# A change to a kernel

A Trainium2 kernel in raw Bass for eight cores. Each change is traced through the code before it is run; then its result is given, and at the end why.

## The kernel

This version passes the check below. Parts that the changes do not touch are left out, as marked.

~~~python
from contextlib import ExitStack
import concourse.bass as bass
from concourse import mybir
ALU = mybir.AluOpType
ACT = mybir.ActivationFunctionType
AX = mybir.AxisListType
F32 = mybir.dt.float32
F32R = mybir.dt.float32r
CORES, L, D, H, E, C = 8, 224, 512, 16, 4, 750
HD = D // H
T = L // 2
QT = L // T
KC = D // 128
M = KC
R = 128 // HD
# ... lines 16 to 23 left out
NPV = 2
SPLIT_ROWS = 3 * HD
DMA = 16
class BankRing:
# ... lines 28 to 30 left out
        self.ready = new_sem(f"{name}_bank_ready")
        self.free = [new_sem(f"{name}_bank_free{i}") for i in range(NA)]
    def bank(self, job):
        return self.tiles[self.at[job] % NA]
    def freed(self, job):
        return self.free[self.at[job] % NA]
def take_bank(pe, ring, job):
    if ring.at[job] >= NA:
        pe.wait_ge(ring.freed(job), ring.at[job] // NA)
def wait_done(eng, ring, job):
    eng.wait_ge(ring.ready, ring.at[job] + 1)
def wait_read(eng, ring, job):
    eng.wait_ge(ring.freed(job), ring.at[job] // NA + 1)
class Chain:
    def __init__(self, eng, sem):
        self.eng, self.sem, self.k = eng, sem, 0
    def link(self, ins):
        self.k += 1
        ins.then_inc(self.sem, 1)
        self.eng.wait_ge(self.sem, self.k)
# ... lines 51 to 58 left out
        self.loaded = s("loaded")
# ... lines 60 to 70 left out
        self.p_used = s("p_used")
        self.pv_free = s("pv_free")
        self.dve_chain = s("dve_chain")
        self.o_ready = s("o_ready")
# ... lines 75 to 87 left out
        mm = pe.matmul(o, a, b, start=(i == 0), stop=(i == len(products) - 1))
    return mm
def pe_channels(pe, ring, job, j, w, xnt, tiles=range(2)):
# ... lines 91 to 94 left out
        mm = pe_products(pe, ring.bank(job)[:, c * L:(c + 1) * L],
                         [([part[:, k, m * 128:(m + 1) * 128] for part in w], [part[:, k, :] for part in xnt])
                          for k in range(KC)])
# ... lines 98 to 113 left out
    job = (p * R + r) * (M // 2) + j
# ... lines 115 to 130 left out
def pe_value_products(pe, g, bank, r, t, ones, v, p, with_sums=True):
# ... lines 132 to 179 left out
def dve_rstd(dve, g, chain, c, n=1):
# ... lines 181 to 183 left out
    dve.tensor_scalar(c.veps[:], c.mean_var[:, :, 1], EPS, None, ALU.add).then_inc(g.root_in, 1)
# ... lines 185 to 196 left out
    job = (p * R + r) * (M // 2) + j
# ... lines 198 to 205 left out
def dve_residual(dve, chain, ring, stage, c):
    for q in range(QT):
        job = f"{stage}.out{q}"
        wait_done(dve, ring, job)
        dve.tensor_tensor(c.x_sb[:, q, :], c.x_sb[:, q, :], ring.bank(job)[0:T, :], ALU.add
                          ).then_inc(ring.freed(job), 1)
# ... lines 212 to 214 left out
def dve_norm_groups(dve, g, chain, pv, recip, weighted, o_sb, factors, ahead_of):
    o_chain = Chain(dve, g.o_ready)
    for p in range(g.passes):
        for r in range(R):
# ... lines 219 to 221 left out
            dve.wait_ge(g.p_used, (group + 1) * g.kt + g.slots)
            chain.link(dve.reciprocal(recip[:], bank[:, L:2 * L]))
            o = o_sb[:, r, :]
            dve.scalar_tensor_tensor(out=weighted[:] if p else o, in0=recip[:], scalar=factors[p],
                                     in1=bank[:, 0:L], op0=ALU.mult, op1=ALU.mult).then_inc(g.pv_free, 1)
# ... lines 227 to 229 left out
def dve_norm_split(dve, g, n, chain, o_chain, pv, recip, weighted, o_split, ahead_of):
    for r in range(R):
        bank = pv[r % NPV]
        ahead_of(r)
        dve.wait_ge(g.p_used, n * g.tiles + ((r + 1) * g.kt + g.slots))
        spans = [slice(0, L)] if r < R - 1 else [slice(q * T, (q + 1) * T) for q in range(QT)]
        for span in spans:
            high, low = o_split[:, 0, r, span], o_split[:, 1, r, span]
# ... lines 238 to 252 left out
def load_stack(eng, ready, r, stack, high, low, high_blocks, low_block):
    src = slice(HD * r, HD * (r + 1))
    for block in high_blocks:
        eng.dma_start(stack[HD * block:HD * (block + 1), r, :, :].bitcast(F32), high[src, :, :].bitcast(F32)
                      ).then_inc(ready, DMA)
    eng.dma_start(stack[HD * low_block:HD * (low_block + 1), r, :, :].bitcast(F32), low[src, :, :].bitcast(F32)
                  ).then_inc(ready, DMA)
Q_BLOCKS, K_BLOCKS = ((0, 2), 1), ((0, 1), 2)
WEIGHT_ORDER = [(0, 0), (0, 1), (0, 2), (1, 0), (1, 1), (1, 2), (0, 3), (2, 0), (2, 1),
                (2, 2), (3, 0), (3, 1), (1, 3), (3, 2), (2, 3), (3, 3)]
OUT_WEIGHT = 3
RAW_SLOTS = (3, 4, 0, 1, 2)
RAWS = len(RAW_SLOTS)
# ... lines 266 to 268 left out
def raw_landed(j):
    return DMA * sum(raw_parts(k) for k in range(j % RAWS, j + 1, RAWS))
class Common:
    def __init__(self, nc, ctx):
        def sb(name, shape, dt=F32):
            return ctx.enter_context(nc.sbuf_tensor(name, shape, dt))
        self.bank = [ctx.enter_context(nc.psum_tensor(f"bank{i}", [128, 512], F32)) for i in range(NA)]
        self.st_all = ctx.enter_context(nc.psum_tensor("st", [128, 2 * NST, 512], F32))
        self.st = [self.st_all[:, 2 * i:2 * i + 2, :] for i in range(NST)]
        self.pv = [ctx.enter_context(nc.psum_tensor(f"pv{i}", [128, 512], F32)) for i in range(NPV)]
# ... lines 279 to 283 left out
        self.inv = sb("inv", [T, QT])
        self.rstd = sb("rstd", [T, QT])
# ... lines 286 to 295 stand in the diff
        def new_sem(name):
            return ctx.enter_context(nc.semaphore(name))
# ... lines 298 to 300 left out
        along_scores = ["x.k0", "x.k1", "x.rk0", "x.k2", "x.rk1", "x.k3", "x.rk2", "x.k4"]
# ... lines 302 to 306 left out
        order = (["a.xnt0", "a.xnt1"] + split_a + values_a + along_scores + at_turn
# ... lines 308 to 312 left out
        ring = BankRing(c.bank, order, new_sem, "ax")
# ... lines 314 to 334 left out
        last_divided = new_sem("x_last_divided")
# ... lines 336 to 345 left out
        recip, weighted = sb("recip", [128, L]), sb("weighted", [128, L])
# ... lines 347 to 349 left out
        dist = sb("a_dist", [T, QT, L])
# ... lines 351 to 354 left out
        ctx_sb, rot = sb("x_ctx", [128, KC, C]), sb("x_rot", [128, 128])
        with ExitStack() as early_scope:
            w_halves = [[sb(f"a_w_{half}{i}", [128, KC, D], F32R, early_scope) for half in ("high", "low")]
                        for i in range(2)]
            xnt_parts = [sb(f"a_xnt_{half}", [128, KC, L], F32R, early_scope) for half in ("high", "low")]
        p_sb = sb("p", [128, a.slots, M, L])
        k_raw, k_high = sb("x_k_raw", [128, M, C]), sb("x_k_high", [128, M, C], F32R)
        cos, sin = sb("x_cos", [128, C]), sb("x_sin", [128, C])
        with ExitStack() as self_scope:
            high = {name: sb(f"a_{name}_high", [128, M, L], F32R, self_scope) for name in names_a}
            low = {name: sb(f"a_{name}_low", [128, M, L], F32R, self_scope) for name in names_a}
# ... lines 366 to 406 left out
        for i in range(R * group_tiles):
            x_order.append(("tile", i))
            left = jobs_x - first_mixed
            jobs = [("job", first_mixed + k) for k in range(i * left // mixed_tiles, (i + 1) * left // mixed_tiles)
                    if i < mixed_tiles]
            pair = [("pair", i // 2 - 2)] * (i >= 4 and i % 2 == 0)
# ... lines 413 to 416 left out
        x_order += [("pair", R * group_tiles // 2 - 2), ("values", R * group_tiles - 1)]
# ... lines 418 to 423 left out
        with nc.Block() as block:
            @block.sync
            def _(sp):
                def load(to, source, sem):
                    sp.dma_start(to, source).then_inc(sem, DMA)
# ... lines 429 to 431 left out
                load(knobs[:, 1:2], decay.partition_broadcast(128), knobs_loaded)
                load(a_w["q"], a_weights["q"], a_w_loaded["q"])
                load(a_w["ks"], a_weights["ks"], a_w_loaded["ks"])
                load(dist[:], dist_in, dist_loaded)
                for name in ("kl", "vs", "vl"):
                    load(a_w[name], a_weights[name], a_w_loaded[name])
# ... lines 438 to 443 stand in the diff
                    load(k_stacks[p][row:row + 1, :, :, :].rearrange("o r m n -> o (r m) n").bitcast(F32),
                         one_row[:, 0:L].unsqueeze(1).broadcast_to([1, R * M, L]), a_rows_set)
                wait_read(sp, ring, "a.ks1")
                for r in range(R):
                    load_stack(sp, a.stack_ready[r], r, q_stack, high["q"], low["q"], *Q_BLOCKS)
                    load_stack(sp, a.stack_ready[r], r, k_stacks[0], high["ks"], low["ks"], *K_BLOCKS)
                wait_done(sp, ring, values_a[-1])
# ... lines 451 to 453 left out
                wait_done(sp, ring, "a.kl1")
# ... lines 455 to 457 left out
                sp.wait_ge(a.p_used, a.tiles + a.slots)
# ... lines 459 to 461 left out
                sp.wait_ge(low_ready, len(context_keys))
                for r in range(R):
                    load_stack(sp, x.stack_ready[r], r, k_stack, k_high, k_raw, *K_BLOCKS)
                sp.wait_ge(q_low_ready, len(turned_queries))
                for r in range(R):
                    load_stack(sp, x.stack_ready[r], r, q_stack, q_high, q_raw, *Q_BLOCKS)
                for r in range(R):
                    wait_read(sp, ring, f"x.max{r}")
                    sp.dma_start(q_stack[x.max_row:x.max_row + 1, r, :, :].bitcast(F32),
                                 max_row[0:M, r % 2, :].bitcast(F32)).then_inc(x.max_in_stack, DMA)
                    for i in ((), (0,), (1,), (2, 3))[r]:
                        wait_done(sp, ring, along_x[-1])
                        load_expert_weight(sp, c, e_weights, i)
            @block.gpsimd
            def _(pool):
# ... lines 477 to 485 left out
                def cosines(job):
                    raw, _, cos_j, _, _ = rotated(job)
                    wait_done(pool, ring, job)
                    pool.tensor_tensor(raw, raw, cos_j, ALU.mult).then_inc(cos_ready, 1)
                def split_sum(job):
                    raw, high_part, _, _, _ = rotated(job)
                    done = turned.index(job) + 1
                    pool.wait_ge(summed, done)
                    pool.tensor_copy(high_part, raw).then_inc(x.high_ready, 1)
                    pool.wait_ge(x.high_ready, done)
                    pool.tensor_tensor(raw, raw, high_part.bitcast(F32), ALU.subtract).then_inc(low_ready, 1)
# ... lines 497 to 503 left out
                for k in range(x_pairs):
# ... lines 505 to 507 left out
                    pool.tensor_tensor(pair_space[k % len(pair_space)][0:CK], p_x[2 * k % x.slots][0:CK],
                                       p_x[(2 * k + 1) % x.slots][0:CK], ALU.add).then_inc(pair_added, 1)
            @block.scalar
            def _(act):
                act.sem_inc(a.exp_done, NST)
                def evacuate(job):
# ... lines 514 to 534 left out
                    act.copy(to, source).then_inc(ring.freed(job), 1)
# ... lines 536 to 540 left out
                def round_behind(job):
                    if job in split_behind:
                        name = split_behind[job]
                        act.wait_ge(a_w_loaded[name], DMA)
                        act.copy(a_w_parts[name][0][:], a_w[name]).then_inc(a_w_rounded, 1)
                evacuate_all(["a.xnt0", "a.xnt1"])
                wait_read(act, ring, "a.xnt1")
                act.copy(xnt_parts[0][:], xnt).then_inc(xnt_rounded, 1)
# ... lines 549 to 564 left out
                for job in turned_queries:
                    raw, high_part, _, _, _ = rotated(job)
# ... lines 567 to 580 left out
            def _(dve):
# ... lines 582 to 591 left out
                def rotate(job):
                    j = turned.index(job)
                    raw, _, _, _, size = rotated(job)
# ... lines 595 to 672 left out
                for i, job in enumerate(turned_queries):
                    raw, high_part, _, _, _ = rotated(job)
# ... lines 675 to 684 left out
                def divide(group):
                    dve.wait_ge(x.o_ready, len(halves) * (group + 1))
                    dve.tensor_tensor(o_sb[:, group, :], recip[:], c.pv[group % NPV][:, 0:L], ALU.mult
                                      ).then_inc(x.pv_free, 1)
# ... lines 689 to 714 left out
            def _(pe):
                pe.sem_inc(a.p_used, a.slots)
                pe.sem_inc(x.p_used, x.slots)
                def step(job, k):
# ... lines 719 to 729 left out
                    if job[2] == "r" and job[3] == "q":
# ... lines 731 to 733 left out
                        last = True
                    elif job[2] == "r":
                        mm = pe.matmul(bank[:, 0:HALF], rot[:], k_raw[:, j // 2, (j % 2) * HALF:(j % 2 + 1) * HALF],
                                       start=True, stop=True)
                        last = True
                    elif job[2] == "k":
                        m, part = j // 2, slice((j % 2) * HALF, (j % 2 + 1) * HALF)
                        last = k == KC - 1
                        mm = pe.matmul(bank[:, 0:HALF], x_w["k"][:, k, m * 128:(m + 1) * 128], ctx_sb[:, k, part],
                                       start=(k == 0), stop=last)
                    else:
                        last = k == KC - 1
# ... lines 746 to 760 left out
                for job in split_a:
# ... lines 762 to 765 left out
                    else:
                        pe.wait_ge(xnt_split, 1)
                        pe.wait_ge(a_w_split, split_weights.index(name) + 1)
                        pe_channels(pe, ring, job, j, a_w_parts[name], xnt_parts)
                for job in values_a:
                    name, j = job[2:-1], int(job[-1])
                    pe.wait_ge(a_w_split, split_weights.index(name) + 1)
# ... lines 773 to 789 left out
                pe.wait_ge(a.o_ready, R)
# ... lines 791 to 812 left out
                def turn(r):
                    pe.wait_ge(x.score_read, (r + 1) * group_jobs)
                    take_bank(pe, ring, f"x.max{r}")
                    for q in range(QT):
                        mm = pe.transpose(ring.bank(f"x.max{r}")[0:M, q * T:(q + 1) * T],
                                          c.neg_max[:, 0, q, M * r:M * (r + 1)], c.ident[0:T, 0:T])
                    mm.then_inc(ring.ready, 1)
                def score_tile(i):
                    r, t = divmod(i, group_tiles)
                    if t == 0:
                        pe.wait_ge(x.max_in_stack, DMA * (r + 1))
                    if i == 0:
                        pe.wait_ge(x.score_read, first_mixed - 1)
                    elif i <= mixed_tiles:
                        pe.wait_ge(x.exp_done, i)
                    elif i == mixed_tiles + 1:
                        pe.wait_ge(x.score_read, jobs_x)
                    else:
                        pe.wait_ge(x.exp_done, i - 1)
                    for m in range(M):
                        mm = pe.matmul(c.st[tile_slot(i)][0:CK, m // 2, (m % 2) * L:(m % 2 + 1) * L],
                                       k_stack[0:x.rows[0], r, m, t * CK:(t + 1) * CK], q_stack[0:x.rows[0], r, m, :],
                                       start=True, stop=True)
                    mm.then_inc(x.st_ready, 1)
                def value_tile(i):
                    r, t = divmod(i, group_tiles)
                    pe.wait_ge(x.exp_done, i + 1)
                    if t == 0 and r >= NPV:
                        pe.wait_ge(x.pv_free, r - 1)
                    pe_value_products(pe, x, c.pv[r % NPV], r, t, c.ones, v, p_x[i % x.slots], i // 2 >= x_pairs)
# ... lines 843 to 864 left out
                for q in range(QT):
                    pe.wait_ge(last_divided, q + 1)
                    pe_output(pe, ring, f"x.out{q}", q, [x_w["out"]], [o_sb])
def load_expert_weight(eng, c, weights, j):
    e, i = WEIGHT_ORDER[j]
    slot = j % RAWS
    to, sem = c.w[:, RAW_SLOTS[slot], :, :], c.raw_loaded[slot]
    if i != OUT_WEIGHT:
        eng.dma_start(to, weights[i][e, :, :, :]).then_inc(sem, DMA)
        return
# ... lines 875 to 881 stand in the diff
        def new_sem(name):
            return ctx.enter_context(nc.semaphore(f"e_{name}"))
        last = E - 1
        pairs = M // 2
        turns = QT * pairs
# ... lines 887 to 900 stand in the diff
        split_high, split = new_sem("split_high"), new_sem("split")
        logits_ready, logits_read = new_sem("logits_ready"), new_sem("logits_read")
# ... lines 903 to 906 left out
        w_rounded, w_ready = new_sem("w_rounded"), new_sem("w_ready")
        qk_ready, bo_added, stored = new_sem("qk_ready"), new_sem("bo_added"), new_sem("stored")
# ... lines 909 to 915 stand in the diff
        raw = sb("raw", [128, KC, L])
        xn = sb("xn", [T, QT, D])
        qk = {name: sb(name, [128, 2, M, L]) for name in "qk"}
        v = sb("v", [T, 2, QT, D])
        p_sb = sb("p", [128, slots, R, 2, L])
        o_split = sb("o_split", [128, 2, M, L], F32R)
        recip = sb("recip", [128, L])
# ... lines 923 to 929 stand in the diff
        top, total, above = (sb(name, [T, QT]) for name in ("top", "total", "above"))
        mask = sb("mask", [T, E, QT])
        one = sb("one", [T, 128])
        ones_row, diagonals = sb("ones_row", [T, 128], F32R), sb("diagonals", [T, E, QT, T], F32R)
        mask_row = sb("mask_row", [128, E, L], F32R)
# ... lines 935 to 938 left out
            return ap.rearrange("p e t -> p t e")
        def over_tokens(ap):
# ... lines 941 to 946 stand in the diff
                sp.dma_start(router_w_sb[:], router_w).then_inc(router_loaded, DMA)
                sp.dma_start(router_bias[:], router_b.partition_broadcast(T)).then_inc(router_loaded, DMA)
# ... lines 949 to 955 stand in the diff
                    load_expert_weight(sp, c, weights, j)
                for q in range(QT):
                    wait_read(sp, ring, f"{last}.out{q}")
                    sp.dma_start(out[q], c.x_sb[:, q, :]).then_inc(stored, DMA)
                sp.wait_ge(stored, QT * DMA)
            @block.gpsimd
# ... lines 962 to 968 stand in the diff
            @block.scalar
            def _(act):
                def round_weight(e, i):
                    j = WEIGHT_ORDER.index((e, i))
                    if e > 0:
                        wait_done(act, ring, f"{e - 1}." + ("q1", "k1", "v1", "out1")[i])
                    act.wait_ge(c.raw_loaded[j % RAWS], raw_landed(j))
                    act.copy(w_high[:, i], c.w[:, RAW_SLOTS[j % RAWS], :, :]).then_inc(w_rounded, 1)
                def channels(job):
                    e, name, j = int(job[0]), job[2], int(job[3])
                    wait_done(act, ring, job)
                    for a in range(2):
                        m = 2 * j + a
                        ins = act.activation(qk[name][:, e % 2, m, :], ring.bank(job)[:, a * L:(a + 1) * L],
                                             ACT.Identity, bias=bias[name][:, e, m:m + 1])
# ... lines 984 to 989 stand in the diff
                    if n >= slots:
                        act.wait_ge(p_used, 2 * (n - slots + 1))
                    act.activation(p_sb[0:T, n % slots].rearrange("p r a n -> p r (a n)"), c.st_all[0:T, :, 0:2 * L],
                                   ACT.Exp, bias=mask[:, e, i % QT:i % QT + 1], scale=scale).then_inc(exp_done, 1)
                round_weight(0, 0)
                st = c.st[0][:, :, 0:2 * L]
                act.wait_ge(turned, 1)
                act.copy(halves_of_banks(raw[:]), st).then_inc(raw_ready, 1)
                act.copy(halves_of_banks(xnt[:, 0, :, :]), st).then_inc(split_high, 1)
                round_weight(0, 1)
# ... lines 1000 to 1006 stand in the diff
                channels("0.k0")
                channels("0.k1")
                round_weight(1, 1)
                for i in range(2):
                    act.wait_ge(mask_spread, i + 1)
                    act.copy(mask_row[:, 2 * i:2 * i + 2, :].rearrange("p e n -> p (e n)"), c.pv[i][:, 0:2 * L]
                             ).then_inc(mask_copied, 1)
# ... lines 1014 to 1035 stand in the diff
                for q in range(QT):
                    ins = dve.tensor_scalar(xn[:, q, :], c.x_sb[:, q, :], c.mean_var[:, q, 0:1], c.rstd[:, q:q + 1],
                                            ALU.subtract, ALU.mult)
                ins.then_inc(normed, 1)
                chain.link(dve.tensor_reduce(pick32[:], c.ident[:].rearrange("p (r d) -> p d r", r=R), AX.X, ALU.add))
                dve.tensor_copy(picks[:], pick32[:, 0:M].unsqueeze(2).broadcast_to([128, M, T])).then_inc(picks_set, 1)
                dve.wait_ge(split_high, 1)
                dve.tensor_tensor(halves_of_banks(xnt[:, 1, :, :]), c.st[0][:, :, 0:2 * L],
                                  halves_of_banks(xnt[:, 0, :, :]).bitcast(F32), ALU.subtract).then_inc(split, 1)
# ... lines 1045 to 1048 left out
                for q in range(QT):
                    ins = dve.tensor_tensor(logits[:, :, q:q + 1], c.pv[1][0:T, q * E:(q + 1) * E].unsqueeze(2),
# ... lines 1051 to 1054 left out
                dve.tensor_tensor(shifted[:], logits[:], over_tokens(top[:]), ALU.subtract).then_inc(shifted_ready, 1)
# ... lines 1056 to 1064 left out
                dve.tensor_scalar(mask[:], rank[:], MASKED, -MASKED, ALU.mult, ALU.add).then_inc(mask_ready, 1)
                dve.wait_ge(mask_ready, 1)
                dve.tensor_tensor(diagonals[:].rearrange("p e q n -> p (e q) n"),
                                  c.ident[0:T, 0:T].unsqueeze(1).broadcast_to([T, E * QT, T]),
                                  mask[:].rearrange("p e q -> p (e q)").unsqueeze(2).broadcast_to([T, E * QT, T]),
                                  ALU.mult).then_inc(diagonal_ready, 1)
                dve.wait_ge(probs_ready, 1)
                chain.link(dve.tensor_reduce(total[:], per_token(probs[:]), AX.X, ALU.add))
# ... lines 1073 to 1079 stand in the diff
                    dve.tensor_reduce(neg_max[:, q, :, 2 * pair:2 * pair + 2],
                                      c.st_all[0:T, :, 0:2 * L].rearrange("p r (a n) -> p r a n", a=2),
                                      AX.X, ALU.max, negate=True).then_inc(score_read, 1)
# ... lines 1083 to 1102 stand in the diff
                                             op0=ALU.mult, op1=ALU.add).then_inc(ring.freed(job), 1)
                def divide(e, m):
                    bank = c.pv[m % NPV]
                    high, low = o_split[:, 0, m, :], o_split[:, 1, m, :]
                    pair, a = divmod(m, 2)
# ... lines 1108 to 1139 stand in the diff
            def _(pe):
# ... lines 1141 to 1146 stand in the diff
                    e, what, j = int(job[0]), job[2:-1], int(job[-1])
                    wait_weight(e, ["q", "k", "v", "out"].index(what))
# ... lines 1149 to 1155 stand in the diff
                def scores(e, j):
                    pair, q = divmod(j, QT)
                    n = turns * e + j
                    if j == 0:
                        pe.wait_ge(qk_ready, len(early) * (e + 1))
                        for job in early[1::2]:
                            wait_read(pe, ring, f"{e}.{job}")
                        if e:
                            pe.wait_ge(exp_done, n)
                    else:
                        pe.wait_ge(score_read, n)
                    for a in range(2):
                        m = 2 * pair + a
                        for r in range(R):
                            pe.matmul(c.st_all[0:T, r, a * L:(a + 1) * L],
                                      qk["q"][rows_of(r), e % 2, m, q * T:(q + 1) * T],
                                      qk["k"][rows_of(r), e % 2, m, :], start=True, stop=False)
                        for r in range(R):
                            mm = pe.matmul(c.st_all[0:T, r, a * L:(a + 1) * L], picks[rows_of(r), 0, :],
                                           mask_row[rows_of(r), e, :], start=False, stop=True)
                    mm.then_inc(score_ready, 1)
                def turn(e, pair):
                    pe.wait_ge(score_read, turns * e + QT * (pair + 1))
                    if pair:
                        pe.wait_ge(max_copied, pairs * e + pair)
                    elif e:
                        pe.wait_ge(o_ready, M * e - 1)
                    for q in range(QT):
                        mm = pe.transpose(c.pv[0][:, q * T:(q + 1) * T], neg_max[:, q].rearrange("p r d -> p (r d)"),
                                          c.ident[0:T, 0:T])
                    mm.then_inc(max_turned, 1)
                def score_tile(e, i):
                    pair, t = divmod(i, QT)
                    n = turns * e + i
                    if i == 0:
                        pe.wait_ge(max_copied, pairs * e + 1)
                        pe.wait_ge(score_read, turns * (e + 1))
                    else:
                        pe.wait_ge(exp_done, n)
                    if t == 0 and pair:
                        pe.wait_ge(max_copied, pairs * (e + 1))
                    for a in range(2):
                        m = 2 * pair + a
                        for r in range(R):
                            pe.matmul(c.st_all[0:T, r, a * L:(a + 1) * L],
                                      qk["k"][rows_of(r), e % 2, m, t * T:(t + 1) * T],
                                      qk["q"][rows_of(r), e % 2, m, :], start=True, stop=False)
                        for r in range(R):
                            mm = pe.matmul(c.st_all[0:T, r, a * L:(a + 1) * L], picks[rows_of(r), m, :],
                                           max_row[rows_of(r), pair, :], start=False, stop=True)
                    mm.then_inc(st_ready, 1)
                def value_tile(e, i):
                    pair, t = divmod(i, QT)
                    n = turns * e + i
                    if i == 0:
                        pe.wait_ge(max_copied, pairs * (e + 1))
                        for q in range(QT):
                            wait_read(pe, ring, f"{e}.v{q}")
                    pe.wait_ge(exp_done, n + 1)
# ... lines 1215 to 1221 stand in the diff
                                head = R * m + r
                                left = c.ones[0:T, :] if sums else v[:, e % 2, t, head * HD:(head + 1) * HD]
                                mm = pe.matmul(c.pv[m % NPV][rows_of(r), sums * L:(sums + 1) * L], left,
                                               p_sb[0:T, n % slots, r, a, :], start=(t == 0 and not sums),
                                               stop=(t == QT - 1), skip_group_check=True)
                        mm.then_inc(p_used, 1)
# ... lines 1228 to 1244 left out
                for i in range(2):
                    pe.matmul(c.pv[i][:, 0:2 * L], ones_row[:],
                              diagonals[:, 2 * i:2 * i + 2].rearrange("p e q n -> p (e q n)"), start=True, stop=True
                              ).then_inc(mask_spread, 1)
# ... lines 1249 to 1279 stand in the diff
    from concourse.bass_utils import run_bass_kernel_spmd
    nc = bacc.Bacc("TRN2", target_bir_lowering=False, num_devices=CORES)
    arrays = [{} for _ in range(CORES)]
    def declare(name, parts):
        parts = [np.ascontiguousarray(a) for a in parts]
        for core in range(CORES):
# ... lines 1286 to 1299 left out
    a_weights = {name: shared(f"a_w_{name}", a) for name, a in (
# ... lines 1301 to 1303 left out
    x_weights = {name: shared(f"x_w_{name}", a) for name, a in (
        ("q", rows(get("L0_xattn_Wq").T)), ("k", rows(wkv[:, :, 0].reshape(D, D))),
        ("v", rows(wkv[:, :, 1].reshape(D, D))), ("out", head_rows(np.ascontiguousarray(get("L0_xattn_Wo").T))))}
    e_weights = [shared(f"e_w_{name}", rows(get(f"L0_ffn_w{name}"))) for name in "qkv"]
    e_weights.append(shared("e_w_out", head_rows(get("L0_ffn_wo"))))
    place = np.arange(L)
    dist = np.abs(place[:, None] - place).astype(np.float32).reshape(QT, T, L).transpose(1, 0, 2)
    pair = np.arange(HD // 2, dtype=np.float32)
    theta = np.power(np.float32(10000.0), np.float32(2.0) * pair / np.float32(HD)).astype(np.float32)
    angle = (np.arange(C, dtype=np.float32)[:, None] / theta).astype(np.float32)
    cos, sin = (np.tile(np.repeat(f(angle), 2, axis=-1).T, (R, 1)).astype(np.float32) for f in (np.cos, np.sin))
    rot = np.zeros((128, 128), np.float32)
# ... lines 1316 to 1342 left out
~~~

## The check

Each version is built for the chip and then run in the instruction-level simulator with its race detector on. The run must end, and the outputs must be finite and agree with the reference within bounds. A version can fail by a data race, a semaphore race, a deadlock, NaN or inf, wrong values, a read of memory that it has not written, or a refusal by the build. The simulator fills memory that was never written with NaN and refuses most reads of bytes that still belong to an earlier tile. The race detector takes semaphore waits and drains, with what follows from them, as order. Queue order serves between TensorE's matmuls and transposes, except in the row-tile case below; on another engine it does not order a compute instruction's write after an earlier compute instruction's read, whatever the distance. It also counts as data races, when nothing orders them, two engines on one PSUM bank and 32-partition quadrant, reads included; two matmuls from different row tiles of one tiling mode into one bank and quadrant; and two Pool instructions in which different Q7 cores both read or both write the same 16 partitions, the cores being counted from each operand's start partition. A wait on an engine's compute instruction covers its earlier compute instructions. Most reads of SBUF or PSUM bytes last written under another tensor's name are refused, padding included.

## Change 1, to the kernel above

~~~diff
--- before.py
+++ after.py
@@ -286,10 +286,12 @@
         self.ident = sb("ident", [128, 128])
         self.ones = sb("ones", [128, HD])
         self.neg_max = sb("neg_max", [T, 2, QT, H])
+        self.value_bias = sb("value_bias", [128, E, M])
+        self.value_bias_loaded = ctx.enter_context(nc.semaphore("value_bias_loaded"))
         self.w = sb("w", [128, 5, KC, D])
         self.raw_loaded = [ctx.enter_context(nc.semaphore(f"raw_loaded{i}")) for i in range(RAWS)]
 def attentions(nc, c, x_in, a_weights, mix, decay, dist_in, ident_in, ctx_in, x_weights, cos_in, sin_in, rot_in,
-               e_weights):
+               e_weights, value_bias):
     with ExitStack() as ctx:
         def sb(name, shape, dt=F32, scope=ctx):
             return scope.enter_context(nc.sbuf_tensor(name, shape, dt))
@@ -438,6 +440,8 @@
                 load(x_w["k"], x_weights["k"], x_w_loaded["k"])
                 load(ctx_sb[:], ctx_in, ctx_loaded)
                 load(rot[:], rot_in, tables_loaded)
+                sp.dma_start(c.value_bias[:], value_bias.rearrange("e (m p) -> p e m", p=128),
+                             allow_slow_non_contiguous=True).then_inc(c.value_bias_loaded, DMA)
                 sp.wait_ge(constants_set, 3)
                 for p in range(2):
                     row = a.max_row + p
@@ -875,7 +879,7 @@
     for r in range(R):
         eng.dma_start(to[HD * r:HD * (r + 1), :, :],
                       weights[i][e, :, r, :].rearrange("(m d) n -> d m n", m=M)).then_inc(sem, DMA)
-def experts(nc, c, router_w, router_b, weights, bq_in, bk_in, bv_in, bo_in, out):
+def experts(nc, c, router_w, router_b, weights, bq_in, bk_in, bo_in, out):
     with ExitStack() as ctx:
         def sb(name, shape, dt=F32):
             return ctx.enter_context(nc.sbuf_tensor(f"e_{name}", shape, dt))
@@ -887,14 +891,17 @@
         slots = 3
         scale = 0.5
         early = ["q0", "q1", "k0", "k1"]
-        beside = {0: [["1.q0"], ["1.q1"], ["1.k0"], ["1.k1"]], last: [[], [f"{last - 1}.out0"], [f"{last - 1}.out1"], []]}
-        for e in range(1, last):
-            beside[e] = [[f"{e + 1}.q0", f"{e + 1}.q1"], [f"{e + 1}.k0"], [f"{e - 1}.out0", f"{e + 1}.k1"],
-                         [f"{e - 1}.out1"]]
+        beside_scores = [[[f"{e + 1}.{job}"] for job in early] for e in range(last)]
+        beside_scores.append([[], [f"{last}.v0"], [f"{last}.v1"], [f"{last - 1}.out0"]])
+        beside_tiles = [[["1.v0"], ["1.v1"], [], []]]
+        for e in range(1, last - 1):
+            beside_tiles.append([[f"{e - 1}.out0"], [f"{e - 1}.out1"], [f"{e + 1}.v0"], [f"{e + 1}.v1"]])
+        beside_tiles.append([[f"{last - 2}.out0"], [f"{last - 2}.out1"], [], []])
+        beside_tiles.append([[f"{last - 1}.out1"], [], [], []])
         order = [f"0.{job}" for job in early + ["v0", "v1"]]
         for e in range(E):
-            order += [job for jobs in beside[e] for job in jobs]
-            order += [f"{e + 1}.v0", f"{e + 1}.v1"] if e < last else [f"{last}.out0", f"{last}.out1"]
+            order += [job for jobs in beside_scores[e] + beside_tiles[e] for job in jobs]
+        order += [f"{last}.out0", f"{last}.out1"]
         ring = BankRing(c.bank, order, new_sem, "ring")
         loaded, router_loaded = new_sem("biases_loaded"), new_sem("router_loaded")
         normed, turned, raw_ready = new_sem("normed"), new_sem("turned"), new_sem("raw_ready")
@@ -909,7 +916,7 @@
         score_ready, score_read = new_sem("score_ready"), new_sem("score_read")
         max_turned, max_copied = new_sem("max_turned"), new_sem("max_copied")
         st_ready, exp_done, p_used = new_sem("st_ready"), new_sem("exp_done"), new_sem("p_used")
-        o_ready = new_sem("o_ready")
+        o_ready, last_divided, last_ready = new_sem("o_ready"), new_sem("last_divided"), new_sem("last_ready")
         chained = new_sem("dve_chain")
         w_high, w_low = (sb(f"w_{half}", [128, 4, KC, D], F32R) for half in ("high", "low"))
         xnt = sb("xnt", [128, 2, KC, L], F32R)
@@ -923,7 +930,7 @@
         neg_max = sb("neg_max", [T, QT, R, HD])
         max_row = sb("max_row", [128, pairs, L], F32R)
         bias = {"q": sb("bq", [128, E, M]), "k": sb("bk", [128, E, M])}
-        bv, bo = sb("bv", [T, E, D]), sb("bo", [T, E, D])
+        bv, bo = c.value_bias, sb("bo", [T, E, D])
         router_w_sb, router_bias = sb("router_w", [128, KC, E]), sb("router_bias", [T, E])
         logits, shifted, probs, gate, rank = (
             sb(name, [T, E, QT]) for name in ("logits", "shifted", "probs", "gate", "rank"))
@@ -941,6 +948,8 @@
             return ap.unsqueeze(1).broadcast_to([T, E, QT])
         def rows_of(r):
             return slice(HD * r, HD * (r + 1))
+        o_last = raw
+        last_parts = [(m, slice(0, L)) for m in range(M - 1)] + [(M - 1, slice(q * T, (q + 1) * T)) for q in range(QT)]
         with nc.Block() as block:
             @block.sync
             def _(sp):
@@ -949,7 +958,6 @@
                 sp.dma_start(bias["q"][:], bq_in).then_inc(loaded, DMA)
                 sp.dma_start(bias["k"][:], bk_in).then_inc(loaded, DMA)
                 sp.dma_start(bo[:], bo_in.partition_broadcast(T)).then_inc(loaded, DMA)
-                sp.dma_start(bv[:], bv_in.partition_broadcast(T)).then_inc(loaded, DMA)
                 for j in range(RAWS_EARLY, len(WEIGHT_ORDER)):
                     if j >= RAWS:
                         sp.wait_ge(w_ready, j - RAWS + 1)
@@ -962,7 +970,7 @@
             def _(pool):
                 pool.memset(neg_max[:], 0.0).then_inc(constants_set, 1)
                 pool.memset(one[:], 1.0).then_inc(constants_set, 1)
-                for j, (e, i) in enumerate(WEIGHT_ORDER):
+                for j, (e, i) in enumerate(WEIGHT_ORDER[:-1]):
                     pool.wait_ge(w_rounded, j + 1)
                     pool.tensor_tensor(w_low[:, i], c.w[:, RAW_SLOTS[j % RAWS], :, :], w_high[:, i].bitcast(F32),
                                        ALU.subtract).then_inc(w_ready, 1)
@@ -984,6 +992,15 @@
                         if a == 0:
                             ins.then_inc(qk_ready, 1)
                     ins.then_inc(ring.freed(job), 1)
+                def values(e, q):
+                    job = f"{e}.v{q}"
+                    wait_done(act, ring, job)
+                    act.copy(v[:, e % 2, q, :], ring.bank(job)[0:T, :]).then_inc(ring.freed(job), 1)
+                def add_value_bias(k):
+                    m, span = last_parts[k]
+                    act.wait_ge(last_divided, k + 1)
+                    act.activation(o_last[:, m, span], o_last[:, m, span], ACT.Identity, bias=bv[:, last, m:m + 1]
+                                   ).then_inc(last_ready, 1)
                 def exps(e, i):
                     n = turns * e + i
                     act.wait_ge(st_ready, n + 1)
@@ -1000,7 +1017,8 @@
                 act.wait_ge(shifted_ready, 1)
                 act.activation(probs[:], shifted[:], ACT.Exp).then_inc(probs_ready, 1)
                 round_weight(0, 2)
-                act.wait_ge(loaded, 4 * DMA)
+                act.wait_ge(loaded, 3 * DMA)
+                act.wait_ge(c.value_bias_loaded, DMA)
                 channels("0.q0")
                 channels("0.q1")
                 round_weight(1, 0)
@@ -1014,22 +1032,30 @@
                 round_weight(1, 2)
                 round_weight(0, 3)
                 act.wait_ge(mask_ready, 1)
+                for q in range(QT):
+                    values(0, q)
                 for e in range(E):
                     if 0 < e < last:
                         round_weight(e + 1, 2)
-                    if e < last:
-                        channels(f"{e + 1}.q0")
-                        channels(f"{e + 1}.q1")
-                        if e + 2 < E:
-                            round_weight(e + 2, 0)
-                        channels(f"{e + 1}.k0")
-                        channels(f"{e + 1}.k1")
-                        if e + 2 < E:
-                            round_weight(e + 2, 1)
+                    for j in range(turns):
+                        for job in beside_scores[e][j]:
+                            if job[2] in "qk":
+                                channels(job)
+                            elif job[2] == "v":
+                                values(e, int(job[3]))
+                        if j % QT == 1 and e + 2 < E:
+                            round_weight(e + 2, j // QT)
                     for i in range(turns):
+                        if i == QT and e == 0:
+                            values(1, 0)
                         exps(e, i)
-                        if i == 0 and e > 0:
+                        if i == QT - 1 and 0 < e < last:
                             round_weight(e, 3)
+                        if i == turns - 1 and e < last - 1:
+                            for q in range(0 if e else 1, QT):
+                                values(e + 1, q)
+                for k in range(len(last_parts)):
+                    add_value_bias(k)
             @block.vector
             def _(dve):
                 chain, o_chain = Chain(dve, chained), Chain(dve, o_ready)
@@ -1073,7 +1099,8 @@
                 chain.link(dve.reciprocal(total[:], total[:]))
                 chain.link(dve.tensor_tensor(probs[:], probs[:], over_tokens(total[:]), ALU.mult))
                 chain.link(dve.tensor_tensor(gate[:], probs[:], rank[:], ALU.mult))
-                dve.wait_ge(loaded, 4 * DMA)
+                dve.wait_ge(loaded, 3 * DMA)
+                dve.wait_ge(c.value_bias_loaded, DMA)
                 def maxima(e, j):
                     pair, q = divmod(j, QT)
                     dve.wait_ge(score_ready, turns * e + j + 1)
@@ -1083,20 +1110,17 @@
                 def max_rows(e, pair):
                     dve.wait_ge(max_turned, pairs * e + pair + 1)
                     dve.tensor_copy(max_row[:, pair, :], c.pv[0][:, 0:L]).then_inc(max_copied, 1)
-                def values(e, q):
-                    job = f"{e}.v{q}"
-                    wait_done(dve, ring, job)
-                    dve.tensor_tensor(v[:, e % 2, q, :], ring.bank(job)[0:T, :], bv[:, e, :], ALU.add
-                                      ).then_inc(ring.freed(job), 1)
                 def add_output_bias(e):
                     for q in range(QT):
                         if e:
-                            wait_read(dve, ring, f"{e - 1}.out{q}")
+                            dve.wait_ge(bo_added, QT * (e - 1) + (q + 1))
                         dve.scalar_tensor_tensor(out=c.x_sb[:, q, :], in0=bo[:, e, :], scalar=gate[:, e, q:q + 1],
                                                  in1=c.x_sb[:, q, :], op0=ALU.mult, op1=ALU.add).then_inc(bo_added, 1)
                 def add_output(e, q):
                     job = f"{e}.out{q}"
-                    dve.wait_ge(bo_added, QT * e + (q + 1))
+                    if e:
+                        wait_read(dve, ring, f"{e - 1}.out{q}")
+                    dve.wait_ge(bo_added, QT * E)
                     wait_done(dve, ring, job)
                     dve.scalar_tensor_tensor(out=c.x_sb[:, q, :], in0=ring.bank(job)[0:T, :],
                                              scalar=gate[:, e, q:q + 1], in1=c.x_sb[:, q, :],
@@ -1108,32 +1132,40 @@
                     dve.wait_ge(p_used, 2 * (turns * e + QT * (pair + 1) - 1) + a + 1)
                     chain.link(dve.reciprocal(recip[:], bank[:, L:2 * L]))
                     chain.link(dve.tensor_tensor(bank[:, 0:L], recip[:], bank[:, 0:L], ALU.mult))
-                    chain.link(dve.tensor_copy(high, bank[:, 0:L]))
-                    o_chain.link(dve.tensor_tensor(low, bank[:, 0:L], high.bitcast(F32), ALU.subtract))
-                values(0, 0)
-                values(0, 1)
+                    chain.link(dve.tensor_scalar(high, bank[:, 0:L], bv[:, e, m:m + 1], None, ALU.add))
+                    o_chain.link(dve.scalar_tensor_tensor(out=low, in0=bank[:, 0:L], scalar=bv[:, e, m:m + 1],
+                                                          in1=high.bitcast(F32), op0=ALU.add, op1=ALU.subtract))
+                def divide_last(k):
+                    m, span = last_parts[k]
+                    bank = c.pv[m % NPV]
+                    pair, a = divmod(m, 2)
+                    dve.wait_ge(p_used, 2 * (turns * last + QT * (pair + 1) - 1) + a + 1)
+                    chain.link(dve.reciprocal(recip[:, span], bank[:, L:2 * L][:, span]))
+                    dve.tensor_tensor(o_last[:, m, span], recip[:, span], bank[:, span], ALU.mult
+                                      ).then_inc(last_divided, 1)
+                    dve.wait_ge(last_divided, k + 1)
                 for e in range(E):
                     maxima(e, 0)
+                    if e:
+                        divide(e - 1, 2)
                     maxima(e, 1)
+                    if e:
+                        divide(e - 1, 3)
                     max_rows(e, 0)
-                    if e == last:
-                        add_output(e - 1, 0)
                     maxima(e, 2)
-                    if 0 < e < last:
-                        add_output(e - 1, 0)
                     maxima(e, 3)
-                    if e:
-                        add_output(e - 1, 1)
                     max_rows(e, 1)
-                    add_output_bias(e)
+                    if e == 0:
+                        for other in range(E):
+                            add_output_bias(other)
+                    else:
+                        for q in range(QT):
+                            add_output(e - 1, q)
                     if e < last:
-                        values(e + 1, 0)
-                    divide(e, 0)
-                    divide(e, 1)
-                    if e < last:
-                        values(e + 1, 1)
-                    divide(e, 2)
-                    divide(e, 3)
+                        divide(e, 0)
+                        divide(e, 1)
+                for k in range(len(last_parts)):
+                    divide_last(k)
                 for q in range(QT):
                     add_output(last, q)
             @block.tensor
@@ -1141,6 +1173,8 @@
                 w = [[half[:, i, :, :] for half in (w_high, w_low)] for i in range(4)]
                 xnt_parts = [xnt[:, half, :, :] for half in range(2)]
                 o_parts = [o_split[:, half, :, :] for half in range(2)]
+                last_weight = WEIGHT_ORDER.index((last, OUT_WEIGHT))
+                w_last = c.w[:, RAW_SLOTS[last_weight % RAWS], :, :]
                 def wait_weight(e, i):
                     pe.wait_ge(w_ready, WEIGHT_ORDER.index((e, i)) + 1)
                 def do(job):
@@ -1149,7 +1183,7 @@
                     if what == "v":
                         pe_values(pe, ring, job, j, w[2], xnt_parts, T)
                     elif what == "out":
-                        pe.wait_ge(o_ready, M * (e + 1))
+                        pe.wait_ge(o_ready, M * e + M)
                         pe_output(pe, ring, job, j, w[3], o_parts)
                     else:
                         pe_channels(pe, ring, job, j, w["qk".index(what)], xnt_parts)
@@ -1215,7 +1249,9 @@
                     for a in range(2):
                         m = 2 * pair + a
                         g = M * e + m
-                        if t == 0 and g >= NPV:
+                        if t == 0 and e == last and pair:
+                            pe.wait_ge(last_divided, m - NPV + 1)
+                        elif t == 0 and g >= NPV:
                             pe.wait_ge(o_ready, g - NPV + 1)
                         for sums in range(2):
                             for r in range(R):
@@ -1249,31 +1285,46 @@
                 do("0.v0")
                 do("0.v1")
                 pe.wait_ge(mask_copied, 2)
+                def last_output(k):
+                    m, span = last_parts[k]
+                    pe.wait_ge(last_ready, k + 1)
+                    for q in range(span.start // T, span.stop // T):
+                        job = f"{last}.out{q}"
+                        if m == 0:
+                            take_bank(pe, ring, job)
+                        mm = pe.matmul(ring.bank(job)[0:T, :], o_last[:, m, q * T:(q + 1) * T], w_last[:, m, :],
+                                       start=(m == 0), stop=(m == M - 1))
+                        if m == M - 1:
+                            mm.then_inc(ring.ready, 1)
                 for e in range(E):
                     for j in range(turns):
-                        scores(e, j)
                         if j == QT:
                             turn(e, 0)
-                        for job in beside[e][j]:
+                        scores(e, j)
+                        if j == 0 and e:
+                            value_tile(e - 1, turns - 1)
+                        for job in beside_scores[e][j]:
                             do(job)
-                    score_tile(e, 0)
-                    turn(e, 1)
-                    if e < last:
-                        do(f"{e + 1}.v0")
-                    for i in range(1, turns):
+                    for i in range(turns):
                         score_tile(e, i)
-                        if i == turns - 1 and e < last:
-                            do(f"{e + 1}.v1")
-                        value_tile(e, i - 1)
-                    value_tile(e, turns - 1)
-                for q in range(QT):
-                    do(f"{last}.out{q}")
+                        if i == 0:
+                            turn(e, 1)
+                        for job in beside_tiles[e][i]:
+                            do(job)
+                        if i:
+                            value_tile(e, i - 1)
+                pe.wait_ge(c.raw_loaded[last_weight % RAWS], raw_landed(last_weight))
+                last_output(0)
+                last_output(1)
+                value_tile(last, turns - 1)
+                for k in range(2, len(last_parts)):
+                    last_output(k)
 def decoder_layer(nc, x, ctx_t, a_weights, mix, decay, dist, ident, x_weights, cos, sin, rot, router_w, router_b,
                   e_weights, bq, bk, bv, bo, out):
     with ExitStack() as ctx:
         c = Common(nc, ctx)
-        attentions(nc, c, x, a_weights, mix, decay, dist, ident, ctx_t, x_weights, cos, sin, rot, e_weights)
-        experts(nc, c, router_w, router_b, e_weights, bq, bk, bv, bo, out)
+        attentions(nc, c, x, a_weights, mix, decay, dist, ident, ctx_t, x_weights, cos, sin, rot, e_weights, bv)
+        experts(nc, c, router_w, router_b, e_weights, bq, bk, bo, out)
 def kernel(**inputs):
     import numpy as np
     import concourse.bacc as bacc
~~~

### Trace

1. The diff in order.
- Common gains `value_bias` [128, 4, 4] fp32 (64 bytes a partition) and the semaphore `value_bias_loaded`.
- attentions gains one SP DMA that fills it.
- experts loses `bv_in`; new job lists `beside_scores` and `beside_tiles` set the ring order.
- New semaphores are `last_divided` and `last_ready`. `bv` (8 KiB) gives way to `c.value_bias`, and `o_last = raw`.
- The `loaded` count drops from 4 to 3 DMAs. Pool splits 15 weights instead of 16.
- ACT takes over `values` (no bias) and gains `add_value_bias`.
- DVE adds the value bias in `divide`, gains `divide_last`, and adds all output biases while e is 0.
- PE moves value tile 3 of each expert behind the next expert's first scores, moves `turn(e, 0)` ahead of `scores(e, 2)`, and does the last output in fp32 by parts.

2. Constants: turns = 4, pairs = 2, last = 3, slots = 3. `c.st_all[0:T, r, ...]` with four r takes four banks and `pv` two, so the ring has NA = 2.

3. Ring order: 0.q0 to 0.v1 are 0..5; 1.q0, q1, k0, k1, v0, v1 are 6..11; 2.q0..k1 are 12..15; 0.out0/1 are 16, 17; 2.v0/1 are 18, 19; 3.q0..k1 are 20..23; 1.out0/1 are 24, 25; 3.v0/1 are 26, 27; 2.out0/1 are 28, 29; 3.out0/1 are 30, 31. PE issues exactly this sequence. In `last_output` both banks are taken at m = 0, while `ring.ready` rises at k = 3 (q 0) and k = 4 (q 1), so 31 and 32 arrive in order.

4. Is the value bias laid out right? `"e (m p) -> p e m"` puts channel 128m + p at partition p. `value_tile` places head R*m + r on rows 32r.., so channel (4m + r)*32 + d is also 128m + p. Each row divided by its own sum turns a bias on v into the same bias on o. The values agree.

5. Is it landed before use? ACT and DVE both run `wait_ge(c.value_bias_loaded, DMA)`, and only one DMA increments it. `loaded` now has three DMAs (bq, bk, bo) and waits for 3*DMA. In the source the e and m steps are 512 and 128, so they merge into one run of 16; the kwarg names the element-wise access. The declaration of `bv` is left out; its earlier `partition_broadcast(T)` into [T, E, D] implies [E, D].

6. Weight order on ACT: (0,0), (0,1), (0,2), (1,0), (1,1), (1,2), (0,3); e 0: (2,0), (2,1); e 1: (2,2), (3,0), (3,1), (1,3); e 2: (3,2), (2,3). That is WEIGHT_ORDER without its last entry, matching Pool's 15. Does anything wait for w_ready 16? SP's largest wait is 15 - 5 + 1 = 11 and PE's is 15 for (2,3); job 3.out never enters `do`.

7. Weight 15 lands in slot 0 after w_ready 11, so ACT and Pool have read entry 10. PE waits `raw_landed(15)`, the full sum of its slot's loads. `w_last` and `o_last` are both fp32, with 128 rows, 112 columns out and 512 moving: one bank.

8. Ring waits, e 0. 1.q0 (6) needs 0.v0 freed, by ACT `values(0, 0)` after `round_weight(1, 2)`, which needs only 0.v1 done. 1.v0 and 1.v1 need 1.k0 and 1.k1 freed, done in the ACT score loop. ACT runs `values(1, 0)` before exps(0,2) and `values(1, 1)` after exps(0,3); 2.q0 and 2.q1 then find their banks free.

9. e 1: 0.out0 waits o_ready 4. DVE runs divide(0,2) after maxima(1,0) and divide(0,3) after maxima(1,1). These need p_used 7 and 8, from value_tile(0,3), which PE issues right behind scores(1,0). value_tile(0,3) and divide(0,2) precede turn(1,0), whose wait is o_ready 3. 2.v0 needs 0.out0 freed by `add_output(0, 0)`, which DVE reaches after max_rows(1,1); turn(1,1) follows score_tile(1,0). No cycle.

10. e 3: 3.v0 needs 1.out0 freed (DVE, e 2). 2.out0 waits o_ready 12, and divide(2,3) comes after maxima(3,1). 2.out1 needs 3.v1 freed by ACT, whose `values(3, 1)` stands before exps(3,0). 3.out0/1 need 2.out0/1 freed, done by DVE before `divide_last(0)`. The order holds.

11. Does ACT overwrite v too early? `values(2, q)` writes half 0, last read by value_tile(0,3). It waits on 2.v's `ring.ready`, issued later on PE; matmuls complete in program order, as the Trainium skill's TensorE page says, so that read is covered. `values(3, q)` reuses half 1, last read by value_tile(1,3), well before 3.v0.

12. p slots: exps(1,0), n = 4, waits p_used 4; exps(1,2), n = 6, waits 8, which the deferred value_tile(0,3) gives before any tile of e 1. exps(3,3) waits 26, from n = 12. All are available.

13. pv banks. value_tile(e,0) waits o_ready 4e - 1 and 4e; value_tile(e,2) waits 4e + 1 and 4e + 2 from divide(e,0) and (e,1). `turn(e, 1)` writes pv[0] before value_tile(e,0), which waits max_copied 2(e + 1). For e = 3, value_tile(3,2) waits last_divided 1 and 2; divide_last(0) and (1) wait p_used 27 and 28, produced by value_tile(3,1). DVE and PE are therefore never together on one pv bank, the collision the skill's PSUM page describes.

14. o_split reuse: divide(1,0) writes it while 0.out might still read it? `add_output(0, 1)` stands ahead and waits 0.out1 done. The same holds for e 2 through 1.out1.

15. New divide operands: `high` is bank plus a [128, 1] scalar; `low` has in0 in PSUM and in1 in SBUF, so at most one tensor comes from PSUM. Each link waits on its own semaphore before the next instruction. In `divide_last`, recip is linked before the product, and `wait_ge(last_divided, k + 1)` precedes its next write.

16. raw as o_last: the early router data was written by ACT. The router lines that read it are left out, but they sit before PE's expert loop, and DVE has waited on much later PE increments. ACT adds the bias in place after last_divided k + 1; PE waits last_ready k + 1. All five parts are written before being read.

17. Tail: PE runs last_output(0) and (1), then value_tile(3,3). ACT's exps(3,3) precedes add_value_bias(0), and DVE parts 0 and 1 do not need value_tile(3,3). divide_last(2) waits p_used 31, then parts 2 to 4 flow. No cycle.

18. x_sb: bo_added reaches 8; entry (e, q) waits 2(e - 1) + q + 1, its own predecessor. add_output waits 8, then for e > 0 the previous output freed. Every read-modify-write is ordered.

19. The removed DVE `values(0, q)` waited for 0.v done; the first maxima waits score_ready, later on PE, so that cover remains. neg_max: maxima(e,2) follows max_rows(e,0), which waits for turn(e,0), so moving turn earlier opens no race.

20. Weighing: no fault was found. The riskiest new access is the deferred value_tile(e-1,3) in pv[0] against `turn(e, 0)`, closed by `pe.wait_ge(o_ready, M * e - 1)`. What remains open is the build's view of the strided DMA and 64 more bytes in attentions, whose total cannot be formed. The forecast is that it passes.

Verdict before the run: it passes the check (chance of passing: 85 in 100).

### Result

The version passed the check. It also gave the right result on a Trainium2 chip.

## Why change 1 passed

A near version failed with a data race:

~~~text
PsumBankConflict: PSUM bank conflict (core 0): DVE READ(pv1) and the earlier Activation READ(pv1) both use PSUM bank 7, partitions 0-31, and nothing orders them: the earlier instruction is Activation instruction #162 and engine DVE is only synchronized with Activation instructions through #160.
Prior Instruction I-2306 : ACT Activation wait:S[e_last_divided]>=4 out=[dt.float32@e_raw_set+672:[[896, 128], [1, 112]]] in=[dt.float32@pv1_set:[[512, 128], [1, 112]], dt.float32@value_bias_set+15:[[16, 128], [1, 1]], 1, 0] func=ActivationFunctionType.Identity  update:S[e_last_ready]++1
[cut]
~~~

From that version to this one:

~~~diff
--- before.py
+++ after.py
@@ -1000,5 +1000,5 @@
                     m, span = last_parts[k]
                     act.wait_ge(last_divided, k + 1)
-                    act.activation(o_last[:, m, span], c.pv[m % NPV][:, span], ACT.Identity, bias=bv[:, last, m:m + 1]
+                    act.activation(o_last[:, m, span], o_last[:, m, span], ACT.Identity, bias=bv[:, last, m:m + 1]
                                    ).then_inc(last_ready, 1)
                 def exps(e, i):
@@ -1142,5 +1142,6 @@
                     dve.wait_ge(p_used, 2 * (turns * last + QT * (pair + 1) - 1) + a + 1)
                     chain.link(dve.reciprocal(recip[:, span], bank[:, L:2 * L][:, span]))
-                    dve.tensor_tensor(bank[:, span], recip[:, span], bank[:, span], ALU.mult).then_inc(last_divided, 1)
+                    dve.tensor_tensor(o_last[:, m, span], recip[:, span], bank[:, span], ALU.mult
+                                      ).then_inc(last_divided, 1)
                     dve.wait_ge(last_divided, k + 1)
                 for e in range(E):
@@ -1250,5 +1251,5 @@
                         g = M * e + m
                         if t == 0 and e == last and pair:
-                            pe.wait_ge(last_ready, m - NPV + 1)
+                            pe.wait_ge(last_divided, m - NPV + 1)
                         elif t == 0 and g >= NPV:
                             pe.wait_ge(o_ready, g - NPV + 1)
~~~

The tail is where it could most easily have broken. `last_parts` ends with (3, first half) and (3, second half), so `divide_last(3)` and `divide_last(4)` both use `c.pv[1]`. Once `last_divided` reaches 4, DVE waits for nothing from ACT before part 4, while ACT starts `add_value_bias(3)`.

The near version's ACT read `c.pv[m % NPV][:, span]`. Its message fits part 3: wait 4, `e_raw_set+672` = 3 × 224, bias offset 15 = 3 × 4 + 3, input pv1. The DVE instruction is not named; it is likely part 4's `reciprocal` over `bank[:, L:2 * L][:, span]`. Other columns do not help. The rule is in the message and on the Trainium skill's PSUM page: two engines on one bank and quadrant conflict, reads included. That page measured ScalarE-read with VectorE-read colliding on trn2; no chip run of the near version is shown here.

Here DVE writes `o_last[:, m, span]` and ACT works in place on `o_last[:, m, span]`, in SBUF, so in the tail ACT leaves pv alone. PE may then reuse a bank on `last_divided`: `value_tile(3, 2)` waits for 1 and 2, which DVE raises after its last read of the bank for that part.

The trace in hindsight. The forecast was right. Step 16 decided it by noting that ACT adds the bias "in place" in `o_last`, but it did not draw the bank consequence. Step 13 tested pv for DVE and PE and left out ACT, the partner in the near version's conflict; step 20 put the main risk at `turn(e, 0)`.

Step 8 is false in "which needs only 0.v1 done": `round_weight(1, 2)` also waits `raw_loaded` for entry 5, and `round_weight(0, 3)` and `mask_ready` stand before `values(0, 0)`. Its order still holds. Step 18 gives the waits of `add_output` in the wrong order: for e > 0 the code first waits for the previous output to be freed and then for `bo_added` 8. Both waits stand before the read, so its conclusion is unchanged.

NA = 2 in step 2, the `bv` shape in step 5 and the router's reads of `raw` in step 16 rest on left-out lines. The pass settles the build doubts over the strided DMA and the 64 bytes.

To carry over. When a tail is cut into parts and handed from VectorE to ScalarE, check whether consecutive parts share a PSUM bank: disjoint columns and reads on both sides do not keep the two engines apart.
